# Four cross-attention layers with feed-forward, expert self-attention and gated memory fusion

A Trainium2 kernel in raw Bass, and a series of changes to it. Each change is traced through the code, then its result is given.

The kernel runs four layers over 8 batches of 100 tokens, and each layer attends to a context of 1444 keys. In an attention layer SP loads the context and queries of a batch, and in layer 0 its mask. TensorE makes queries, scores, transposes and products in the banks of `ps`, ScalarE and VectorE move them out, the queries and transposes as a rounded part and a remainder, and the Pool makes the low parts of the context and the diagonals. `plan` gives TensorE, ScalarE, VectorE and the Pool one list of query and score pieces to interleave with the current group's tiles, so the next group or batch is prepared while the present one finishes. Each kind of attention instruction has a semaphore in `A`, and `wait` turns layer, batch and index into a count that orders readers behind writers and buffer reuse behind last reads.

## The inputs

The reference program's inputs, by name, type and shape:

~~~text
x: float32 [8, 100, 256]
ctx_1024: float32 [8, 1444, 128]
pos_1xS: int32 [1, 100]
mask_BxS2_bk0: bool [8, 1444]
mask_BxS_ik0: int32 [8, 100]
L0_xattn_ln_q_g: float32 [256]
L0_xattn_ln_q_b: float32 [256]
L0_xattn_Wq: float32 [256, 1024]
L0_xattn_Wkv: float32 [128, 2048]
L0_xattn_Wo: float32 [1024, 256]
L0_xattn_attn_gate: float32 [1]
L0_xattn_ln_ff_g: float32 [256]
L0_xattn_ln_ff_b: float32 [256]
L0_xattn_W1: float32 [256, 1024]
L0_xattn_W2: float32 [1024, 256]
L0_xattn_ff_gate: float32 [1]
L1_xattn_ln_in_w: float32 [256]
L1_xattn_ln_post_attn_w: float32 [256]
L1_xattn_ln_post_cross_w: float32 [256]
L1_xattn_v_qkv: float32 [256, 768]
L1_xattn_l_qkv: float32 [256, 768]
L1_xattn_v_dense: float32 [256, 256]
L1_xattn_l_dense: float32 [256, 256]
L1_xattn_cq_w: float32 [256, 128]
L1_xattn_ckv_w: float32 [128, 256]
L1_xattn_cdense_w: float32 [128, 256]
L1_xattn_v_gate: float32 [256, 688]
L1_xattn_v_up: float32 [256, 688]
L1_xattn_v_down: float32 [688, 256]
L1_xattn_l_gate: float32 [256, 688]
L1_xattn_l_up: float32 [256, 688]
L1_xattn_l_down: float32 [688, 256]
L2_xattn_W_mem: float32 [256, 128]
L2_xattn_W_gate: float32 [256, 512]
L2_xattn_b_gate: float32 [256]
L2_xattn_norm_w: float32 [256]
L3_xattn_W_mem: float32 [256, 128]
L3_xattn_W_gate: float32 [256, 512]
L3_xattn_b_gate: float32 [256]
L3_xattn_norm_w: float32 [256]
~~~

## The kernel

This version passes the check below. Parts that the changes do not touch are left out, as marked.

~~~python
import numpy as np
import concourse.bass as bass
from concourse import mybir
from contextlib import ExitStack
FP32 = mybir.dt.float32
FP32R = mybir.dt.float32r
U8 = mybir.dt.uint8
I32 = mybir.dt.int32
ALU = mybir.AluOpType
ACT = mybir.ActivationFunctionType
AX = mybir.AxisListType
P = 128
B, S, D = 8, 100, 256
T = B * S
HALF = T // 2
C = D // P
SK, DM = 1444, 128
HEADS = 16
DH0 = 64
F0 = 1024
HD1, CHD1 = 16, 8
FF1 = 688
FC1 = -(-FF1 // P)
BIG = 3.0e38
FMAX = 3.4e38
CHUNKS = 12
FULL = 10
TAIL = (SK - FULL * P) // 2
assert FULL * P + 2 * TAIL == SK
def chunk_rows(c):
    return P if c < FULL else TAIL
def chunk_start(c):
    return c * P if c < FULL else FULL * P + (c - FULL) * TAIL
PIECES = [(0, 512), (512, 1024), (1024, SK)]
WIDE = dict(groups=[[128] * 4, [128] * 3, [128] * 3, [128, 128, 64]],
            q_pieces=[(0, 3), (3, 6), (6, 8), (8, 11), (11, 14), (14, 16)],
            tiles=[[c] for c in range(CHUNKS)], ring=3, item_slots=10, rb_slot=8)
NARROW = dict(groups=[[S]], q_pieces=[(0, 1)],
              tiles=[[0, 1, 2, 3], [4, 5, 6, 7], [8, 9], [10, 11]], ring=2, item_slots=3, rb_slot=3)
ATTS = [dict(WIDE, kind=0, c_pieces=2), dict(WIDE, kind=1, c_pieces=1),
        dict(NARROW, kind=2, c_pieces=1), dict(NARROW, kind=3, c_pieces=1)]
def head_at(n):
    return 2 * n if n < HEADS // 2 else 2 * n - HEADS + 1
LEAD = 1024
def batch_counts(a):
    nu = sum(len(g) for g in a["groups"])
    ng, nt, nq = len(a["groups"]), len(a["tiles"]), len(a["q_pieces"])
    return dict(raw_t=16, raw_n=32, raw_m=16 if a["kind"] == 0 else 0, q_in=16,
                t_hi=1, n_hi=1, t_lo=1, n_lo=1, bias=1 if a["kind"] == 0 else 0,
                qbd=1 if a["kind"] == 1 else 0, q_mm=nq, q_hi=nq, q_lo=nq,
                s_mm=3 * nu, s_neg=3 * nu, nmax=nu, p_exp=nu, rden=nu, diag=nu,
                t_mm=ng * nt, pt_hi=ng * nt, pt_lo=ng * nt, pv_mm=ng * nt,
                rb_mm=ng, rb_sb=ng, o_ev=ng, c_mm=a["c_pieces"], c_ev=a["c_pieces"])
COUNTS = [batch_counts(a) for a in ATTS]
STARTED_BY = dict(sync=["raw_t", "raw_n", "raw_m", "q_in"],
# ... lines 56 to 59 left out
def build_layers(nc, ins, out):
    ctx = ExitStack()
    with ctx:
        def sb(name, shape, dt=FP32):
            return ctx.enter_context(nc.sbuf_tensor(name, shape, dt))
        def sem(name):
            return ctx.enter_context(nc.semaphore(name))
# ... lines 67 to 95 left out
        ps = ctx.enter_context(nc.psum_tensor("ps", [P, 8, 512], FP32))
# ... lines 97 to 153 left out
        tt_one = big[:, T:2 * T].rearrange("p (b s) -> p b s", b=B)
        VEC = {n: k for k, n in enumerate(
            ["ln_q_g", "ln_q_b", "ln_ff_g", "ln_ff_b", "ln_in", "ln_cross", "ln_post", "n2", "n3", "b2", "b3"])}
        def vcol(name, c):
            return vec[:, 2 * VEC[name] + c:2 * VEC[name] + c + 1]
        A = {n: sem(n) for names in STARTED_BY.values() for n in names}
        passed = {n: sem(f"passed_{n}") for n in ("loads", "scores")}
        load_consts = sem("load_consts")
        load_x = sem("load_x")
        load_w0 = sem("load_w0")
        load_wo = sem("load_wo")
        load_w12 = sem("load_w12")
        load_qkv = sem("load_qkv")
        load_w1att = sem("load_w1att")
        load_d1 = sem("load_d1")
        load_rot = sem("load_rot")
        load_cd = sem("load_cd")
        load_gu = sem("load_gu")
        load_down = sem("load_down")
        load_w23 = sem("load_w23")
        consts = sem("consts")
        NORMS = ["q", "ff", "in", "cross", "post", "n2", "n3"]
        mean_mm = sem("mean_mm")
        centred = sem("centred")
        squared = sem("squared")
        var_mm = sem("var_mm")
        std_ok = sem("std_ok")
        norm_step = sem("norm_step")
        norm_ok = sem("norm_ok")
        gates_ok = sem("gates_ok")
        DENSE = ["q0", "o0", "f1", "f2", "qk", "rt", "vt", "d1", "cq", "cd", "gu", "dn", "g2", "g3"]
        mm = {n: sem(f"{n}_mm") for n in DENSE}
        ev = {n: sem(f"{n}_ev") for n in DENSE}
        rt_s = sem("rt_s")
        rt_c = sem("rt_c")
        xe_v = sem("xe_v")
        xe_l = sem("xe_l")
        gu_h = sem("gu_h")
        gu_silu = sem("gu_silu")
        pos_ok = sem("pos_ok")
        cossin_mm = sem("cossin_mm")
        cossin_ok = sem("cossin_ok")
        bias_zero = sem("bias_zero")
        gu_v = sem("gu_v")
        vm_step = sem("vm_step")
        wcv_step = sem("wcv_step")
        fuse = sem("fuse")
        rope = sem("rope")
        sa_in = [sem("sa_in_even"), sem("sa_in_odd")]
        sa_kbd = sem("sa_kbd")
        sa_s = sem("sa_s")
        sa_m = sem("sa_m")
        sa_x = sem("sa_x")
        sa_sub = sem("sa_sub")
        sa_e = sem("sa_e")
# ... lines 209 to 218 left out
        def at(l, name, i, j, k=0):
            n = COUNTS[l][name]
            return i * (2 * n) + (base[l][name] + j * n + k)
        def done(l, name):
            return base[l + 1][name]
        def wait(eng, l, name, i, j, k=0):
            eng.wait_ge(A[name], at(l, name, i, j, k))
        def carry_wait(eng, name):
            eng.sem_inc(passed[name], 1)
        def next_batch(i, j):
            return i, j + 1
        def plan(a, k, nxt):
            groups = a["groups"]
            last = k == len(groups) - 1
            if last and not nxt:
                return []
            ng = 0 if last else k + 1
            items = [("q", x) for x in range(len(a["q_pieces"]))] if last else []
            items += [("s", ng, u, j) for u in range(len(groups[ng])) for j in range(3)]
            n = len(items)
            return [(m * a["item_slots"] // n, it) for m, it in enumerate(items)]
        def unit_index(a, g, u):
            return sum(len(x) for x in a["groups"][:g]) + u
        def unit_col(a, g, u):
            return sum(sum(x) for x in a["groups"][:g]) + sum(a["groups"][g][:u])
        def slot_of(a, g, u, j):
            odd = (g if len(a["groups"]) > 1 else j) % 2
            return 4 * odd + u
        def q_cols(a, x):
            h0, h1 = a["q_pieces"][x]
            return h0 * S, h1 * S
        def q_need(a, col):
            return next(x + 1 for x in range(len(a["q_pieces"])) if q_cols(a, x)[1] >= min(col, q_cols(a, len(a["q_pieces"]) - 1)[1]))
        def s_cols(a):
            return P if a["kind"] < 2 else S
        block = ctx.enter_context(nc.Block())
        @block.sync
        def _(sp):
# ... lines 257 to 259 left out
            for dst, src in [(vec[:, :], ins["vec"]), (ident[:, :], ins["ident"]),
                             (hmask8[:, :], ins["hmask8"]), (hmask16[:, :], ins["hmask16"]),
                             (tgate[:, :], ins["gates"].partition_broadcast(P)),
                             (postab, ins["postab"]), (pos_i, ins["pos"].partition_broadcast(P)),
                             (tt_i, ins["tt"].partition_broadcast(P))]:
                sp.dma_start(dst, src).then_inc(load_consts, 16)
            sp.dma_start(wq, ins["wq"]).then_inc(load_w0, 16)
            sp.dma_start(wk0, ins["wk0"]).then_inc(load_w0, 16)
            sp.dma_start(wv0, ins["wv0"]).then_inc(load_w0, 16)
            def attention_loads(l):
                a = ATTS[l]
                with sp.Fori(0, B // 2) as i:
                    for j in range(2):
                        b = sp.snap(i * 2 + j)
                        wait(sp, l, "n_lo", i, j - 1, 1)
                        carry_wait(sp, "loads")
                        sp.dma_start(raw[:, 0:SK], ins["ctxT"][bass.ds(b, 1), :, :].rearrange("o p k -> p (o k)"))\
                          .then_inc(A["raw_t"], 16)
                        if l == 1:
                            wait(sp, l, "qbd", i, j - 1, 0)
                        else:
                            wait(sp, l, "q_mm", i, j - 1, 0)
                        carry_wait(sp, "loads")
                        if l == 0:
                            sp.dma_start(qb[:, j, :].rearrange("p (c t) -> p c t", c=8),
                                         big8[:, :, bass.ds(b * S, S)]).then_inc(A["q_in"], 16)
                        elif l == 1:
                            sp.dma_start(qb[:, j, 0:S], cq[:, bass.ds(b * S, S)]).then_inc(A["q_in"], 16)
                        else:
                            sp.dma_start(qb[:, j, 0:2 * S].rearrange("p (c t) -> p c t", c=C),
                                         x[:, :, bass.ds(b * S, S)]).then_inc(A["q_in"], 16)
                        if l == 0:
                            wait(sp, l, "bias", i, j - 1, 1)
                            carry_wait(sp, "loads")
                            sp.dma_start(mask_u8, ins["mask"][bass.ds(b, 1), :].rearrange("o k -> (o k)")
                                         .partition_broadcast(P)).then_inc(A["raw_m"], 16)
                        wait(sp, l, "t_lo", i, j, 1)
                        carry_wait(sp, "loads")
                        ctx_b = ins["ctx"][bass.ds(b, 1), :, :]
                        rawn = raw.rearrange("p (c d) -> p c d", c=CHUNKS)
                        sp.dma_start(rawn[:, 0:FULL, :], ctx_b[:, 0:FULL * P, :]
                                     .rearrange("o (c p) d -> p (o c) d", p=P)).then_inc(A["raw_n"], 16)
                        sp.dma_start(rawn[0:TAIL, FULL:CHUNKS, :], ctx_b[:, FULL * P:SK, :]
                                     .rearrange("o (c p) d -> p (o c) d", p=TAIL)).then_inc(A["raw_n"], 16)
            sp.wait_ge(ev["q0"], 16)
            attention_loads(0)
# ... lines 306 to 319 left out
            for e in range(2):
                sp.dma_start(wdn1[:, e, :, :], ins["dense1"][e]).then_inc(load_d1, 16)
            sp.wait_ge(rope, 16)
            sp.wait_ge(ev["vt"], 8)
            with sp.Fori(0, B // 2) as i:
                for j in range(2):
                    b = sp.snap(i * 2 + j)
                    sp.wait_ge(sa_ctt, i * 2 + (LEAD + j - 1))
                    carry_wait(sp, "loads")
                    sp.dma_start(qkb[:, j, :, :], qk[:, :, bass.ds(b * S, S)]).then_inc(sa_in[j], 16)
                    sp.dma_start(vb[:, j, :], vtok[:, bass.ds(b, 1), :].rearrange("p o d -> p (o d)"))\
                      .then_inc(sa_in[j], 16)
            sp.wait_ge(ev["cq"], 2)
            attention_loads(1)
            sp.wait_ge(A["t_mm"], done(1, "t_mm"))
            sp.dma_start(wcd, ins["wcd"]).then_inc(load_cd, 16)
            for g in range(2):
                for e in range(2):
# ... lines 338 to 343 left out
            for l in (2, 3):
# ... lines 345 to 349 left out
                sp.dma_start(wmemT, ins["wmemT"][l - 2]).then_inc(load_w23, 16)
                sp.dma_start(wgate, ins["wgate"][l - 2]).then_inc(load_w23, 16)
                if l == 2:
                    sp.wait_ge(ev["dn"], 4)
# ... lines 354 to 360 left out
        def _(pe):
# ... lines 362 to 364 left out
            def bank(t, m):
                return ps[:, 4 * t + m % 4, 0:HALF]
            def half(ap, t):
                return ap[:, t * HALF:(t + 1) * HALF]
            def norm(n, centre):
# ... lines 370 to 379 left out
                for t in range(2):
# ... lines 381 to 383 left out
                    last.then_inc(var_mm, 1)
            def dense(name, tiles, operands, ready):
                for t in range(2):
                    ready(t)
                    for m in range(tiles):
                        if m >= 4:
                            pe.wait_ge(ev[name], t * tiles + m - 3)
                        ops = operands(t, m)
                        rows = ops[0][0].shape[1]
                        for n, (w, v) in enumerate(ops):
                            last = pe.matmul(bank(t, m)[0:rows, :], w, v, start=n == 0, stop=n == len(ops) - 1)
                        last.then_inc(mm[name], 1)
            def attention(l):
# ... lines 397 to 400 left out
                def q_piece(i, j, xq):
                    p = j % 2
                    c0, c1 = q_cols(a, xq)
                    if xq < 3:
                        wait(pe, l, "s_neg", i, j - 1, 3 * nu - 3 + xq + 1)
                    else:
                        wait(pe, l, "q_lo", i, j, xq - 2)
                    if l == 1:
                        wait(pe, l, "qbd", i, j, 1)
                    elif xq == 0:
                        wait(pe, l, "q_in", i, j, 16)
                    dst = ps[:, xq % 3, :]
                    if l == 0:
                        h0, h1 = a["q_pieces"][xq]
                        for n in range(h0, h1):
                            h = head_at(n)
                            r = DH0 * (h % 2)
                            last = pe.matmul(dst[:, (n - h0) * S:(n - h0 + 1) * S], wk0[r:r + DH0, h // 2, :],
                                             qb[r:r + DH0, p, (h // 2) * S:(h // 2 + 1) * S], start=True, stop=True)
                    elif l == 1:
                        last = pe.matmul(dst[:, 0:c1 - c0], wck, qbd1[:, c0:c1], start=True, stop=True)
                    else:
                        for c in range(C):
                            last = pe.matmul(dst[:, 0:S], wmem[:, c, :], qb[:, p, c * S:(c + 1) * S],
                                             start=c == 0, stop=c == C - 1)
                    last.then_inc(A["q_mm"], 1)
                def s_piece(i, j, g, u, jj):
# ... lines 428 to 431 left out
                    if jj == 0:
                        wait(pe, l, "q_lo", i, j, q_need(a, col + m))
                    if n == 0:
                        wait(pe, l, "t_lo", i, j, 1)
                    if n < 3:
                        if nq == 1 and n > 0:
                            wait(pe, l, "s_neg", i, j - 1, 3 * nu - 3 + n + 1)
                        else:
                            wait(pe, l, "q_lo", i, j, nq if nq == 1 else nq - 3 + n + 1)
                    else:
                        wait(pe, l, "s_neg", i, j, n - 2)
                    k0, k1 = PIECES[jj]
                    dst = ps[0:m, jj, 0:k1 - k0]
# ... lines 445 to 447 left out
                def t_tile(i, j, k, c):
                    tt = k * nt + c
                    if c == 0:
                        wait(pe, l, "p_exp", i, j, unit_index(a, k, len(groups[k]) - 1) + 1)
                    wait(pe, l, "pt_lo", i, j, tt - ring + 1)
                    dst = ps[:, 3 + tt % ring, :]
                    off = 0
# ... lines 455 to 461 left out
                def pv_tile(i, j, k, c):
                    p = j % 2
                    tt = k * nt + c
                    if c == 0:
                        wait(pe, l, "n_lo", i, j, 1)
                        wait(pe, l, "o_ev", i, j, k)
                    wait(pe, l, "pt_lo", i, j, tt + 1)
                    w = sum(groups[k])
                    for n, ch in enumerate(tiles[c]):
# ... lines 471 to 476 left out
                def rb(i, j, k):
                    wait(pe, l, "diag", i, j, unit_index(a, k, len(groups[k]) - 1) + 1)
                    if k == 0:
                        wait(pe, l, "c_ev", i, j, 0)
# ... lines 481 to 488 left out
                def c_stage(i, j):
                    wait(pe, l, "o_ev", i, j, ngr)
                    for xc_ in range(a["c_pieces"]):
                        if xc_ == 0:
                            wait(pe, l, "rb_sb", i, j, ngr)
                        else:
                            wait(pe, l, "c_ev", i, j, xc_)
                        if l == 0:
                            for h in range(8 * xc_, 8 * xc_ + 8):
                                r, c = DH0 * (h % 2), (h // 2 - 4 * xc_) * S
                                n = next(n for n in range(HEADS) if head_at(n) == h)
                                last = pe.matmul(ps[r:r + DH0, 7, c:c + S], wv0[:, h * DH0:(h + 1) * DH0],
                                                 outT[:, n * S:(n + 1) * S], start=True, stop=True)
                        elif l == 1:
                            for h in range(HEADS):
                                last = pe.matmul(ps[:, 7, 0:S], wcvh[:, h, :], outT[:, h * S:(h + 1) * S],
                                                 start=h == 0, stop=h == HEADS - 1)
                        else:
                            for c in range(C):
                                last = pe.matmul(ps[:, 7, c * S:(c + 1) * S], wmemT[:, c * P:(c + 1) * P],
                                                 outT[:, 0:S], start=True, stop=True)
                        last.then_inc(A["c_mm"], 1)
                def item(i, j, it):
                    if it[0] == "q":
                        q_piece(i, j, it[1])
                    else:
                        s_piece(i, j, *it[1:])
                def step(i, j, k, nxt):
                    last = k == ngr - 1
                    items = plan(a, k, nxt)
# ... lines 519 to 547 left out
            def ready(t):
                pe.wait_ge(norm_ok, 2 * t + 2)
                if t == 0:
                    pe.wait_ge(load_w0, 48)
                    pe.wait_ge(cossin_ok, 1)
# ... lines 553 to 555 left out
            def ready(t):
                pe.wait_ge(A["c_ev"], done(0, "c_ev"))
                pe.wait_ge(load_wo, 16)
            dense("o0", 2, lambda t, m: [(wo[:, c, m * P:(m + 1) * P], half(big8[:, c, :], t)) for c in range(8)], ready)
            norm(1, True)
            def ready(t):
                pe.wait_ge(norm_ok, 4 + 2 * t + 2)
                pe.wait_ge(load_w12, 32)
            dense("f1", 8, lambda t, m: [(w1[:, c, m * P:(m + 1) * P], half(xn[:, c, :], t)) for c in range(C)], ready)
            def ready(t):
                pe.wait_ge(ev["f1"], 8 * t + 8)
            dense("f2", 2, lambda t, m: [(w2[:, c, m * P:(m + 1) * P], half(big8[:, c, :], t)) for c in range(8)], ready)
            norm(2, False)
            def experts(w, t, m, n=P):
                return [(w[:, e, c, m * P:m * P + n], half(xe[:, e, c, :], t)) for e in range(2) for c in range(C)]
            def ready(t):
                pe.wait_ge(xe_l, t + 1)
                pe.wait_ge(load_qkv, 48)
            dense("qk", 4, lambda t, m: experts(wqkv, t, m), ready)
            for b in range(B):
                if b % 4 == 0:
                    pe.wait_ge(ev["qk"], 4 * (b // 4) + 4)
                for n in range(4):
                    e, c = n // 2, n % 2
# ... lines 580 to 582 left out
            def ready(t):
                pe.wait_ge(ev["vt"], 4 * t + 4)
                pe.wait_ge(load_rot, 32)
            dense("rt", 4, lambda t, m: [(rot, half(qk[:, m, :], t))], ready)
            def sa_scores(i, j):
                p = j % 2
                pe.wait_ge(sa_kbd, i * 2 + (LEAD + j + 1))
                for n in range(4):
                    pe.wait_ge(sa_m, i * 8 + (LEAD + 4 * (j - 1) + n + 1))
                    last = pe.matmul(ps[0:S, n, 0:4 * S], qkb[:, p, n // 2, :], kbd[:, p, 4 * n:4 * n + 4, :],
                                     start=True, stop=True)
                    last.then_inc(sa_s, 1)
# ... lines 595 to 622 left out
            def ready(t):
                pe.wait_ge(xe_l, 2 + t + 1)
                pe.wait_ge(load_d1, 32)
            dense("d1", 2, lambda t, m: experts(wdn1, t, m), ready)
            norm(3, False)
            def ready(t):
                pe.wait_ge(norm_ok, 12 + 2 * t + 2)
# ... lines 630 to 634 left out
            def ready(t):
                pe.wait_ge(A["c_ev"], done(1, "c_ev"))
                pe.wait_ge(load_cd, 16)
# ... lines 638 to 672 left out
                def ready(t):
                    pe.wait_ge(A["c_ev"], done(l, "c_ev"))
# ... lines 675 to 678 left out
        def _(act):
# ... lines 680 to 684 left out
            def bank(t, m):
                return ps[:, 4 * t + m % 4, 0:HALF]
            def tok(ap, t):
                return ap[:, :, t * HALF:(t + 1) * HALF]
# ... lines 689 to 702 left out
            def x_ready(n, t):
                if n == 2:
                    act.wait_ge(ev["f2"], 2 * t + 2)
                elif n == 3:
                    act.wait_ge(ev["d1"], 2 * t + 2)
                elif n == 4:
                    act.wait_ge(ev["cd"], 2 * t + 2)
                else:
                    act.wait_ge(fuse, 4 * (n - 5) + 2 * t + 2)
            def attention(l):
# ... lines 713 to 715 left out
                scale = 1.0 if l < 2 else D ** -0.5
                def q_hi(i, j, xq):
                    wait(act, l, "q_mm", i, j, xq + 1)
                    c0, c1 = q_cols(a, xq)
                    act.activation(qhi[:, j % 2, c0:c1], ps[:, xq % 3, 0:c1 - c0], ACT.Copy, scale=scale)\
                       .then_inc(A["q_hi"], 1)
                def p_exp(i, j, g, u):
                    s = slot_of(a, g, u, j)
                    m = s_cols(a)
                    wait(act, l, "nmax", i, j, unit_index(a, g, u) + 1)
                    act.activation(wide[0:m, s, :], wide[0:m, s, :], ACT.Exp, bias=negmax[0:m, s:s + 1], scale=-1.0,
                                   accum_out=den[0:m, s:s + 1]).then_inc(A["p_exp"], 1)
                def pt_hi(i, j, k, c):
                    tt = k * nt + c
                    kr = chunk_rows(tiles[c][0])
                    w = sum(groups[k]) * len(tiles[c])
                    wait(act, l, "pv_mm", i, j, tt - ring + 1)
                    wait(act, l, "t_mm", i, j, tt + 1)
                    act.activation(pthi[0:kr, tt % ring, 0:w], ps[0:kr, 3 + tt % ring, 0:w], ACT.Copy)\
                       .then_inc(A["pt_hi"], 1)
                def rb_out(i, j, k):
                    g_par = (k if ngr > 1 else j) % 2
                    w = sum(groups[k])
                    wait(act, l, "o_ev", i, j, k - 1)
                    wait(act, l, "rb_mm", i, j, k + 1)
                    act.activation(rbc[:, g_par, 0:w], ps[:, 7, 0:w], ACT.Copy).then_inc(A["rb_sb"], 1)
# ... lines 742 to 753 left out
                def step(i, j, k, nxt):
                    last = k == ngr - 1
                    items = plan(a, k, nxt)
                    bi = next_batch(i, j) if last else (i, j)
                    for s in range(nt + 2):
                        if s < nt:
                            pt_hi(i, j, k, s)
                        for at_slot, it in items:
                            if at_slot == s and it[0] == "q":
                                q_hi(*bi, it[1])
                        for at_slot, it in items:
                            if at_slot == s - 1 and it[0] == "s" and it[3] == 2:
                                p_exp(*bi, it[1], it[2])
                        if s == a["rb_slot"] + 1:
                            rb_out(i, j, k)
                    if last:
                        c_out(i, j)
                for xq in range(len(a["q_pieces"])):
                    q_hi(0, 0, xq)
                for u in range(len(groups[0])):
                    p_exp(0, 0, 0, u)
                with act.Fori(0, B // 2 - 1) as i:
# ... lines 776 to 798 left out
            for t in range(2):
                for m in range(4):
                    act.wait_ge(mm["qk"], 4 * t + m + 1)
                    act.activation(qk[:, m, t * HALF:(t + 1) * HALF], bank(t, m), ACT.Copy).then_inc(ev["qk"], 1)
            for b in range(B):
                act.wait_ge(mm["vt"], b + 1)
                act.activation(vtok[:, b, :], ps[0:S, b, 0:D], ACT.Copy).then_inc(ev["vt"], 1)
            def sa_exp(i, j):
                act.wait_ge(sa_sub, i * 2 + (LEAD + j + 1))
                act.activation(sself[:, :, :], sself[:, :, :], ACT.Exp).then_inc(sa_e, 1)
            def sa_rest(i, j):
                for n in range(4):
                    act.wait_ge(sa_t, i * 8 + (4 * j + n + 1))
                    act.activation(ptself[:, 4 * n:4 * n + 4, :], ps[0:S, 4 + n % 2, 0:4 * S]
                                   .rearrange("p (h q) -> p h q", h=4), ACT.Copy).then_inc(sa_pt, 1)
                act.wait_ge(sa_ctt, i * 2 + (LEAD + j + 1))
                act.activation(ctxT[:, :, bass.ds((i * 2 + j) * S, S)],
                               ps[:, 7, 0:2 * S].rearrange("p (c t) -> p c t", c=C), ACT.Copy).then_inc(sa_out, 1)
# ... lines 817 to 845 left out
        def _(dve):
# ... lines 847 to 851 left out
            def chain(ins):
                steps[0] += 1
                ins.then_inc(norm_step, 1)
                dve.wait_ge(norm_step, steps[0])
            def bank(t, m):
                return ps[:, 4 * t + m % 4, 0:HALF]
            def tok(ap, t):
                return ap[:, :, t * HALF:(t + 1) * HALF]
            def both(ap):
                return ap.unsqueeze(1).to_broadcast([P, C, HALF])
            def norm(n, centre, g, bvec, dst=xn):
                if centre:
                    for t in range(2):
# ... lines 865 to 879 left out
            def residual(name, gcol=None):
                for t in range(2):
                    for m in range(C):
                        dve.wait_ge(mm[name], 2 * t + m + 1)
                        xs = x[:, m, t * HALF:(t + 1) * HALF]
                        if gcol is None:
                            dve.tensor_tensor(xs, bank(t, m), xs, ALU.add).then_inc(ev[name], 1)
                        else:
                            dve.scalar_tensor_tensor(xs, bank(t, m), tgate[:, gcol:gcol + 1], xs, ALU.mult, ALU.add)\
                               .then_inc(ev[name], 1)
            def expert_tokens(n, src, src_ready):
                for t in range(2):
                    src_ready(t)
                    dve.tensor_tensor(tok(xe[:, 0, :, :], t), tok(src, t), both(vm[:, t * HALF:(t + 1) * HALF]), ALU.mult)\
                       .then_inc(xe_v, 1)
            def attention(l):
# ... lines 896 to 900 left out
                def t_hi(i, j):
                    wait(dve, l, "s_mm", i, j - 1, 0)
                    wait(dve, l, "raw_t", i, j, 16)
                    dve.tensor_copy(thi[:, j % 2, :], raw[:, 0:SK]).then_inc(A["t_hi"], 1)
                def n_hi(i, j):
                    wait(dve, l, "pv_mm", i, j - 1, 0)
                    wait(dve, l, "raw_n", i, j, 32)
                    dve.tensor_copy(nhi[:, j % 2, :, :], raw.rearrange("p (c d) -> p c d", c=CHUNKS)).then_inc(A["n_hi"], 1)
                def make_bias(i, j):
                    if l == 0:
                        wait(dve, l, "raw_m", i, j, 16)
                        dve.tensor_scalar(bias[:, j % 2, :], mask_u8, BIG, -BIG, ALU.mult, ALU.add)\
                           .then_inc(A["bias"], 1)
                def q_lo(i, j, xq):
                    c0, c1 = q_cols(a, xq)
                    wait(dve, l, "q_hi", i, j, xq + 1)
                    dve.scalar_tensor_tensor(qlo[:, j % 2, c0:c1], ps[:, xq % 3, 0:c1 - c0], scale,
                                             qhi[:, j % 2, c0:c1].bitcast(FP32), ALU.mult, ALU.subtract)\
                       .then_inc(A["q_lo"], 1)
                def s_neg(i, j, g, u, jj):
                    n = 3 * unit_index(a, g, u) + jj
                    s = slot_of(a, g, u, j)
                    m = s_cols(a)
                    k0, k1 = PIECES[jj]
                    if n == 0 and l > 0 and isinstance(i, int) and i == 0:
                        dve.wait_ge(bias_zero, l)
                    if jj == 0 and u == 0:
                        if n == 0 and l == 0:
                            wait(dve, l, "bias", i, j, 1)
                        wait(dve, l, "t_mm", i, j, (g - 1) * nt)
                    wait(dve, l, "s_mm", i, j, n + 1)
                    carry_wait(dve, "scores")
                    dve.tensor_tensor_reduce(out=wide[0:m, s, k0:k1], in0=ps[0:m, jj, 0:k1 - k0],
                                             in1=bias[0:m, j % 2 if l == 0 else 0, k0:k1], scale=-1.0, scalar=FMAX,
                                             op0=ALU.add, op1=ALU.min, accum_out=negmin3[0:m, s, jj:jj + 1])\
                       .then_inc(A["s_neg"], 1)
                def nmax(i, j, g, u):
                    s = slot_of(a, g, u, j)
                    m = s_cols(a)
                    wait(dve, l, "s_neg", i, j, 3 * unit_index(a, g, u) + 3)
                    dve.tensor_reduce(negmax[0:m, s:s + 1], negmin3[0:m, s, :], AX.X, ALU.min).then_inc(A["nmax"], 1)
                def rden(i, j, g, u):
                    s = slot_of(a, g, u, j)
                    m = s_cols(a)
                    wait(dve, l, "p_exp", i, j, unit_index(a, g, u) + 1)
                    dve.reciprocal(rdn[0:m, s:s + 1], den[0:m, s:s + 1]).then_inc(A["rden"], 1)
                def pt_lo(i, j, k, c):
                    tt = k * nt + c
                    kr = chunk_rows(tiles[c][0])
                    w = sum(groups[k]) * len(tiles[c])
                    wait(dve, l, "pt_hi", i, j, tt + 1)
                    dve.tensor_tensor(ptlo[0:kr, tt % ring, 0:w], ps[0:kr, 3 + tt % ring, 0:w],
                                      pthi[0:kr, tt % ring, 0:w].bitcast(FP32), ALU.subtract).then_inc(A["pt_lo"], 1)
                def o_ev(i, j, k):
                    g_par = (k if ngr > 1 else j) % 2
                    w = sum(groups[k])
                    c0 = unit_col(a, k, 0)
                    if k == 0:
                        wait(dve, l, "c_mm", i, j, 0)
                    wait(dve, l, "rb_sb", i, j, k + 1)
                    wait(dve, l, "pv_mm", i, j, (k + 1) * nt)
                    dve.tensor_tensor(outT[:, c0:c0 + w], ps[:, 6, 0:w], rbc[:, g_par, 0:w], ALU.mult)\
                       .then_inc(A["o_ev"], 1)
                def step(i, j, k, nxt):
                    last = k == ngr - 1
                    items = plan(a, k, nxt)
                    bi = next_batch(i, j) if last else (i, j)
                    nb = next_batch(i, j)
                    for s in range(nt + 2):
                        for at_slot, it in items:
                            if at_slot == s:
                                if it[0] == "q":
                                    q_lo(*bi, it[1])
                                else:
                                    s_neg(*bi, *it[1:])
                                    if it[3] == 2:
                                        nmax(*bi, it[1], it[2])
                        if s < nt:
                            pt_lo(i, j, k, s)
                        for at_slot, it in items:
                            if at_slot == s - 2 and it[0] == "s" and it[3] == 2:
                                rden(*bi, it[1], it[2])
                        if nxt and ngr > 1:
                            if k == 0 and s == 3:
                                t_hi(*nb)
# ... lines 986 to 992 left out
                    o_ev(i, j, k)
                def step_narrow(i, j, nxt):
                    nb = next_batch(i, j)
                    if nxt:
                        t_hi(*nb)
                    step(i, j, 0, nxt)
                    if nxt:
                        n_hi(*nb)
# ... lines 1001 to 1066 left out
            def sa_norm(i, j):
# ... lines 1068 to 1074 left out
                dve.tensor_tensor(ctok.rearrange("p (h d) -> p h d", h=HEADS),
                                  ps[0:S, 6, 0:D].rearrange("p (h d) -> p h d", h=HEADS),
                                  srec.unsqueeze(2).to_broadcast([S, HEADS, HD1]), ALU.mult).then_inc(sa_ct, 1)
            smax, ssum, srec = rstat[0:S, 0:16], rstat[0:S, 16:32], rstat[0:S, 32:48]
            with dve.Fori(0, B // 2) as i:
# ... lines 1080 to 1117 left out
        def _(pool):
# ... lines 1119 to 1142 left out
            def tok(ap, t):
                return ap[:, :, t * HALF:(t + 1) * HALF]
            def expert_tokens(n, src):
                for t in range(2):
                    pool.wait_ge(xe_v, 2 * n + t + 1)
                    pool.tensor_tensor(tok(xe[:, 1, :, :], t), tok(src, t), tok(xe[:, 0, :, :], t), ALU.subtract)\
                        .then_inc(xe_l, 1)
            def attention(l):
                a = ATTS[l]
                groups = a["groups"]
                ngr = len(groups)
                def t_lo(i, j):
                    wait(pool, l, "t_hi", i, j, 1)
                    pool.tensor_tensor(tlo[:, j % 2, :], raw[:, 0:SK], thi[:, j % 2, :].bitcast(FP32), ALU.subtract)\
                        .then_inc(A["t_lo"], 1)
                def n_lo(i, j):
                    wait(pool, l, "n_hi", i, j, 1)
                    pool.tensor_tensor(nlo[:, j % 2, :, :], raw.rearrange("p (c d) -> p c d", c=CHUNKS),
                                       nhi[:, j % 2, :, :].bitcast(FP32), ALU.subtract).then_inc(A["n_lo"], 1)
                def make_qbd(i, j):
                    if l == 1:
                        wait(pool, l, "q_mm", i, j, 0)
                        wait(pool, l, "q_in", i, j, 16)
                        pool.tensor_tensor(qbd1.rearrange("p (h q) -> p h q", h=HEADS),
                                           qb[:, j % 2, 0:S].unsqueeze(1).to_broadcast([P, HEADS, S]),
                                           hmask16[:, :].unsqueeze(2).to_broadcast([P, HEADS, S]), ALU.mult)\
                            .then_inc(A["qbd"], 1)
                def make_diag(i, j, g, u):
                    s = slot_of(a, g, u, j)
                    m = s_cols(a)
                    if u == 0:
                        wait(pool, l, "rb_mm", i, j, g)
                    wait(pool, l, "rden", i, j, unit_index(a, g, u) + 1)
                    pool.tensor_tensor(diag[0:m, u, 0:m], ident[0:m, 0:m], rdn[0:m, s:s + 1].to_broadcast([m, m]),
                                       ALU.mult).then_inc(A["diag"], 1)
                def step(i, j, k, nxt):
                    last = k == ngr - 1
                    if nxt and k == 0:
                        t_lo(*next_batch(i, j))
                    if nxt and k == 2:
                        make_qbd(*next_batch(i, j))
                    for _, it in plan(a, k, nxt):
                        if it[0] == "s" and it[3] == 2:
                            make_diag(*(next_batch(i, j) if last else (i, j)), it[1], it[2])
                    if nxt and k == min(1, ngr - 1):
                        n_lo(*next_batch(i, j))
                make_qbd(0, 0)
                t_lo(0, 0)
                n_lo(0, 0)
                for u in range(len(groups[0])):
                    make_diag(0, 0, 0, u)
                with pool.Fori(0, B // 2 - 1) as i:
                    for j in range(2):
                        for k in range(ngr):
                            step(i, j, k, True)
                for j in range(2):
                    for k in range(ngr):
                        step(B // 2 - 1, j, k, j == 0)
            attention(0)
            expert_tokens(0, xn)
            def make_kbd(i, j):
                pool.wait_ge(sa_in[j], i * 32 + 32)
                for c in range(C):
                    ins_ = pool.tensor_tensor(kbd[:, j, 8 * c:8 * c + 8, :],
                                              qkb[:, j, 2 + c, :].unsqueeze(1).to_broadcast([P, 8, S]),
                                              hmask8[:, :].unsqueeze(2).to_broadcast([P, 8, S]), ALU.mult)
                ins_.then_inc(sa_kbd, 1)
            with pool.Fori(0, B // 2) as i:
# ... lines 1211 to 1216 left out
            pool.tensor_copy(watt[:, 0:16 * (P + CHD1)].rearrange("p (h n) -> p h n", h=HEADS)[:, :, 0:CHD1],
                             wcv.rearrange("p (h d) -> p h d", h=HEADS)).then_inc(wcv_ok, 1)
            pool.wait_ge(ev["cq"], 2)
            pool.memset(bias[:, 0, :], 0.0).then_inc(bias_zero, 1)
# ... lines 1221 to 1242 left out
def _columns(v):
    return v.reshape(C, P).T
def _chunks(w):
    return w.reshape(-1, P, w.shape[1]).transpose(1, 0, 2)
def _constants():
    f = np.float32
    d = np.arange(P) % HD1
    rot = np.zeros((P, P), f)
    rot[(np.arange(P) // HD1) * HD1 + (d + HD1 // 2) % HD1, np.arange(P)] = 1
    inv = (f(1.0) / f(10000.0) ** (np.arange(0, HD1, 2).astype(f) / f(HD1))).astype(f)
    ang = np.outer(np.arange(S).astype(f), inv).astype(f)[:, d % (HD1 // 2)]
    sign = np.where(d < HD1 // 2, f(-1), f(1))
    return dict(
        ident=np.eye(P, dtype=f), rot=rot, postab=np.concatenate([np.cos(ang), np.sin(ang) * sign], 1).astype(f),
        hmask8=(np.arange(P)[:, None] // HD1 == np.arange(8)[None]).astype(f),
        hmask16=(np.arange(P)[:, None] // CHD1 == np.arange(HEADS)[None]).astype(f),
        causal=np.where(np.tril(np.ones((S, S), bool)), f(0), f(-BIG)).astype(f))
def kernel(**inputs):
    import concourse.bacc as bacc
    from concourse.bass_utils import run_bass_kernel_spmd
    g = {k: np.asarray(v) for k, v in inputs.items()}
    g0 = lambda k: g["L0_xattn_" + k]
    g1 = lambda k: g["L1_xattn_" + k]
    ctx = g["ctx_1024"]
    wkv, ckv = g0("Wkv"), g1("ckv_w")
    vec = [g0("ln_q_g"), g0("ln_q_b"), g0("ln_ff_g"), g0("ln_ff_b"), g1("ln_in_w"), g1("ln_post_cross_w"),
           g1("ln_post_attn_w"), g["L2_xattn_norm_w"], g["L3_xattn_norm_w"], g["L2_xattn_b_gate"], g["L3_xattn_b_gate"]]
    f = np.float32
    arrays = dict(
        xT=g["x"].reshape(T, D).T.reshape(C, P, T).transpose(1, 0, 2), ctx=ctx, ctxT=ctx.transpose(0, 2, 1),
        mask=g["mask_BxS2_bk0"], tt=g["mask_BxS_ik0"].reshape(T), pos=g["pos_1xS"].reshape(S),
        vec=np.concatenate([_columns(v) for v in vec] + [np.arange(P, dtype=f)[:, None], np.zeros((P, 1), f)], 1),
        gates=np.concatenate([g0("attn_gate"), g0("ff_gate")]),
        wq=_chunks(g0("Wq")), wk0=_chunks(wkv[:, :F0].T), wv0=wkv[:, F0:], wo=_chunks(g0("Wo")),
        w1=_chunks(g0("W1")), w2=_chunks(g0("W2")),
        qkv=np.stack([_chunks(g1("v_qkv")), _chunks(g1("l_qkv"))]),
        dense1=np.stack([_chunks(g1("v_dense")), _chunks(g1("l_dense"))]),
        wcq=_chunks(g1("cq_w")), wck=ckv[:, :DM].T, wcv=ckv[:, DM:], wcd=g1("cdense_w"),
        gu=np.stack([np.stack([_chunks(g1(e + k)) for e in ("v_", "l_")]) for k in ("gate", "up")]),
        down=np.stack([g1("v_down"), g1("l_down")]),
        wmem=np.stack([_chunks(g[f"L{n}_xattn_W_mem"]) for n in (2, 3)]),
        wmemT=np.stack([g[f"L{n}_xattn_W_mem"].T for n in (2, 3)]),
        wgate=np.stack([_chunks(g[f"L{n}_xattn_W_gate"].T) for n in (2, 3)]),
        **_constants())
    nc = bacc.Bacc("TRN2", target_bir_lowering=False, num_devices=1)
    maps, aps = {}, {}
    for n, v in arrays.items():
        maps["in_" + n] = np.ascontiguousarray(v)
        aps[n] = nc.dram_tensor("in_" + n, v.shape, mybir.dt.from_np(v.dtype), kind="ExternalInput").ap()
    out = nc.dram_tensor("out_xT", (P, C, T), FP32, kind="ExternalOutput").ap()
# ... lines 1293 to 1297 left out
~~~

## The check

Each version is built for the chip and then run in the instruction-level simulator with its race detector on. The run must end, and the outputs must be finite and agree with the reference within bounds. A version can fail by a data race (a PSUM bank conflict among them), a semaphore race, a deadlock, NaN or inf, wrong values, a read of memory that it has not written, or a refusal by the build. The simulator fills memory that was never written with NaN and refuses most reads of bytes that still belong to an earlier tile.

## Change 1, to the kernel above

~~~diff
--- before.py
+++ after.py
@@ -172,7 +172,6 @@
         load_down = sem("load_down")
         load_w23 = sem("load_w23")
         consts = sem("consts")
-        NORMS = ["q", "ff", "in", "cross", "post", "n2", "n3"]
         mean_mm = sem("mean_mm")
         centred = sem("centred")
         squared = sem("squared")
@@ -185,7 +184,6 @@
         mm = {n: sem(f"{n}_mm") for n in DENSE}
         ev = {n: sem(f"{n}_ev") for n in DENSE}
         rt_s = sem("rt_s")
-        rt_c = sem("rt_c")
         xe_v = sem("xe_v")
         xe_l = sem("xe_l")
         gu_h = sem("gu_h")
@@ -230,11 +228,13 @@
         def plan(a, k, nxt):
             groups = a["groups"]
             last = k == len(groups) - 1
-            if last and not nxt:
-                return []
             ng = 0 if last else k + 1
-            items = [("q", x) for x in range(len(a["q_pieces"]))] if last else []
-            items += [("s", ng, u, j) for u in range(len(groups[ng])) for j in range(3)]
+            items = [("s", ng, u, j) for u in range(len(groups[ng])) for j in range(3)] if nxt or not last else []
+            q_items = [("q", x) for x in range(len(a["q_pieces"]))] if nxt else []
+            if last and len(groups) == 1:
+                items = q_items + items
+            elif k == len(groups) - 2:
+                items += q_items
             n = len(items)
             return [(m * a["item_slots"] // n, it) for m, it in enumerate(items)]
         def unit_index(a, g, u):
~~~

The change has `plan` list the wide layers' `q` items after the scores in the step before the last instead of in the last step, and drops `NORMS` and `rt_c`. Two things are to be checked: whether `make_qbd` writes `qbd1` in time for the moved `q` items without a circular wait, and whether `q_piece`, `q_hi` and `q_lo` name the same batch for each item.

On the Pool, `make_qbd(*next_batch(i, j))` runs at `k == 2`. For batch b + 1 it waits for 6(b + 1) counts of `q_mm`, six for each batch up to b, and for its own `q_in`, which SP issues behind `n_lo` of batch b and an earlier `qbd`. Layer 1's `q_piece` waits on `qbd`, and the counts that `make_qbd` needs come from earlier steps, so no circle closes there.

At `k == 2` the list now holds nine `s` items of group 3 and six `q` items. `last` is false, so `bi` is `(i, j)` in `q_hi` and `q_lo`, and `item(i, j, it)` hands one pair to `s_piece` and `q_piece`, the pair the scores need. In batch 0 of layer 0, `q_piece(0, 0, 0)` waits for only 16 counts of `q_in` and reads half 0 of `qb` a second time.

SP loads batch 2 into that half behind `wait(sp, l, "q_mm", i, j - 1, 0)`. At i = 1, j = 0 this asks for 12 − 6 = 6 counts, which batch 0's first six pieces supply. Nothing orders that DMA against the repeated read: a data race on `qb`.

Verdict: it fails with a data race.

Result: the version failed with a data race.

~~~text
RaceCondition: Single-core race (core 0)
READ(work) without proper synchronization with prior op WRITE(work) that updates q_in to 1072, but this READ only waited on q_in >= 1056. The prior op is SDMA packets on HWDGE queue of SP (qSPDynamicHW) engines 0,1,2,3,4,5,6,7,8,9,10,11,12,13,14,15 (#23 on engine 0).
Prior Instruction I-97 :  SP DMACopy out=[dt.float32@work_set+7560:[[9160, 128], [100, 8], [1, 100]]] in=[dt.float32@big_set:R[SP_tmp_95][[6400, 128], [800, 8], [1, 100]]] queue=qSPDynamicHW mode=Copy oob_is_err=True cce_op=AluOpType.bypass single_packet=False ant_dge_precooked=False  update:S[q_in]+=16
[cut]
~~~

## Change 2, to the kernel above

~~~diff
--- before.py
+++ after.py
@@ -270,16 +270,14 @@
                 a = ATTS[l]
                 with sp.Fori(0, B // 2) as i:
                     for j in range(2):
-                        b = sp.snap(i * 2 + j)
+                        b = i * 2 + j
                         wait(sp, l, "n_lo", i, j - 1, 1)
-                        carry_wait(sp, "loads")
                         sp.dma_start(raw[:, 0:SK], ins["ctxT"][bass.ds(b, 1), :, :].rearrange("o p k -> p (o k)"))\
                           .then_inc(A["raw_t"], 16)
                         if l == 1:
                             wait(sp, l, "qbd", i, j - 1, 0)
                         else:
                             wait(sp, l, "q_mm", i, j - 1, 0)
-                        carry_wait(sp, "loads")
                         if l == 0:
                             sp.dma_start(qb[:, j, :].rearrange("p (c t) -> p c t", c=8),
                                          big8[:, :, bass.ds(b * S, S)]).then_inc(A["q_in"], 16)
@@ -290,7 +288,6 @@
                                          x[:, :, bass.ds(b * S, S)]).then_inc(A["q_in"], 16)
                         if l == 0:
                             wait(sp, l, "bias", i, j - 1, 1)
-                            carry_wait(sp, "loads")
                             sp.dma_start(mask_u8, ins["mask"][bass.ds(b, 1), :].rearrange("o k -> (o k)")
                                          .partition_broadcast(P)).then_inc(A["raw_m"], 16)
                         wait(sp, l, "t_lo", i, j, 1)
@@ -1270,7 +1267,7 @@
     f = np.float32
     arrays = dict(
         xT=g["x"].reshape(T, D).T.reshape(C, P, T).transpose(1, 0, 2), ctx=ctx, ctxT=ctx.transpose(0, 2, 1),
-        mask=g["mask_BxS2_bk0"], tt=g["mask_BxS_ik0"].reshape(T), pos=g["pos_1xS"].reshape(S),
+        mask=g["mask_BxS2_bk0"].view(np.uint8), tt=g["mask_BxS_ik0"].reshape(T), pos=g["pos_1xS"].reshape(S),
         vec=np.concatenate([_columns(v) for v in vec] + [np.arange(P, dtype=f)[:, None], np.zeros((P, 1), f)], 1),
         gates=np.concatenate([g0("attn_gate"), g0("ff_gate")]),
         wq=_chunks(g0("Wq")), wk0=_chunks(wkv[:, :F0].T), wv0=wkv[:, F0:], wo=_chunks(g0("Wo")),
~~~

The change uses `i * 2 + j` without `sp.snap`, removes `carry_wait` before the `raw_t`, `q_in` and `raw_m` loads, and passes the mask as `uint8`. Two things are to be checked: whether each load into `raw`, `qb` and `mask_u8` is still held by the `wait` before it, and whether `b` has the right value in every slice that uses it.

`carry_wait` is `eng.sem_inc(passed[name], 1)`: it adds one and waits for nothing. The `wait` lines stay. Counted above the layer's base, batch b's `raw_t` load waits for b counts of `n_lo`, the last readers of `raw` in earlier batches. Its `q_in` load waits until batch b − 2, the last user of half j of `qb`, has been read, through `q_mm` or, in layer 1, `qbd`. The mask load waits for b counts of `bias`, each posted when `make_bias` has read `mask_u8`. The Trainium skill's DMA page places such waits on the issuing sequencer, before dispatch, so each load is still held.

`i` runs from 0 to 3 and j over 0 and 1, so `i * 2 + j` gives 0 to 7 within the iteration that uses it, and `bass.ds(b * S, S)` ends at 800 = `T`. ScalarE already slices with `bass.ds((i * 2 + j) * S, S)`, the same unsnapped expression. SP's queue cannot cast, so the mask already came at one byte per key, and `.view(np.uint8)` keeps those bytes.

Verdict: it passes the check.

Result: the version passed the check.

## Change 3, to the kernel above

~~~diff
--- before.py
+++ after.py
@@ -34,9 +34,9 @@
 PIECES = [(0, 512), (512, 1024), (1024, SK)]
 WIDE = dict(groups=[[128] * 4, [128] * 3, [128] * 3, [128, 128, 64]],
             q_pieces=[(0, 3), (3, 6), (6, 8), (8, 11), (11, 14), (14, 16)],
-            tiles=[[c] for c in range(CHUNKS)], ring=3, item_slots=10, rb_slot=8)
+            tiles=[[c] for c in range(CHUNKS)], ring=3, item_slots=8, c_slot=3, rb_slot=8)
 NARROW = dict(groups=[[S]], q_pieces=[(0, 1)],
-              tiles=[[0, 1, 2, 3], [4, 5, 6, 7], [8, 9], [10, 11]], ring=2, item_slots=3, rb_slot=3)
+              tiles=[[0, 1, 2, 3], [4, 5, 6, 7], [8, 9], [10, 11]], ring=2, item_slots=3, c_slot=1, rb_slot=3)
 ATTS = [dict(WIDE, kind=0, c_pieces=2), dict(WIDE, kind=1, c_pieces=1),
         dict(NARROW, kind=2, c_pieces=1), dict(NARROW, kind=3, c_pieces=1)]
 def head_at(n):
@@ -172,7 +172,6 @@
         load_down = sem("load_down")
         load_w23 = sem("load_w23")
         consts = sem("consts")
-        NORMS = ["q", "ff", "in", "cross", "post", "n2", "n3"]
         mean_mm = sem("mean_mm")
         centred = sem("centred")
         squared = sem("squared")
@@ -185,7 +184,6 @@
         mm = {n: sem(f"{n}_mm") for n in DENSE}
         ev = {n: sem(f"{n}_ev") for n in DENSE}
         rt_s = sem("rt_s")
-        rt_c = sem("rt_c")
         xe_v = sem("xe_v")
         xe_l = sem("xe_l")
         gu_h = sem("gu_h")
~~~

The change lowers the wide `item_slots` from 10 to 8, adds `c_slot` entries, and removes `NORMS` and `rt_c`. Two things are to be checked: whether the engines, with the items of `plan` in their new slots, still reach every wait in an order that has no cycle, and whether no remaining code depends on `NORMS` or `rt_c`.

Every compute engine calls the same `plan`, whose list order is unchanged; only slots move. In the last wide step 6 + 12 = 18 items take slots `m * 8 // 18`: the pieces 0, 0, 0, 1, 1, 2 and the scores 2 to 7. The other steps spread nine items over 0 to 7.

Piece `xq` from 3 on waits for `q_lo` count `xq - 2`, score n below 3 of a new batch for `q_lo` count n + 4, and later scores for `s_neg` count n − 2. Each names the item three before it. Three items span 24 / 18 = 1.33 or 24 / 9 = 2.67 slots, so that item lies in an earlier slot or step. ScalarE runs `p_exp` one slot after an item and VectorE `rden` two slots after; 7 + 2 = 9 is below `nt + 2` = 14. All waits lead backwards, and no cycle forms.

The starting kernel has no `c_slot` key, so its unchanged code does not index one. Norms go by number, as in `norm(2, False)`, and the rotary product signals through `mm["rt"]` in `dense`, without either deleted name.

Verdict: it passes the check.

Result: the version passed the check.

## Change 4, to the kernel above

~~~diff
--- before.py
+++ after.py
@@ -172,7 +172,6 @@
         load_down = sem("load_down")
         load_w23 = sem("load_w23")
         consts = sem("consts")
-        NORMS = ["q", "ff", "in", "cross", "post", "n2", "n3"]
         mean_mm = sem("mean_mm")
         centred = sem("centred")
         squared = sem("squared")
@@ -185,7 +184,6 @@
         mm = {n: sem(f"{n}_mm") for n in DENSE}
         ev = {n: sem(f"{n}_ev") for n in DENSE}
         rt_s = sem("rt_s")
-        rt_c = sem("rt_c")
         xe_v = sem("xe_v")
         xe_l = sem("xe_l")
         gu_h = sem("gu_h")
@@ -970,7 +968,7 @@
                         for at_slot, it in items:
                             if at_slot == s:
                                 if it[0] == "q":
-                                    q_lo(*bi, it[1])
+                                    q_lo(*nb, it[1])
                                 else:
                                     s_neg(*bi, *it[1:])
                                     if it[3] == 2:
@@ -1179,7 +1177,7 @@
                     last = k == ngr - 1
                     if nxt and k == 0:
                         t_lo(*next_batch(i, j))
-                    if nxt and k == 2:
+                    if nxt and k == 1:
                         make_qbd(*next_batch(i, j))
                     for _, it in plan(a, k, nxt):
                         if it[0] == "s" and it[3] == 2:
~~~

The change gives `q_lo` the batch `nb` instead of `bi`, runs `make_qbd` at `k == 1` instead of `k == 2`, and drops `NORMS` and `rt_c`. Two things are to be checked: whether every `q` item that `plan` gives belongs to the next batch, and whether the earlier `make_qbd` overwrites `qbd1` only after its last read and without a circular wait on `q_in`.

`plan` puts `q` items in the list only `if last`, and in that step returns nothing when no batch follows. In VectorE's `step`, `last` makes `bi` equal to `next_batch(i, j)`, which is also how `nb` is set. Every `q_lo` therefore receives the batch it had.

For batch b + 1, `make_qbd` waits for 6(b + 1) counts of `q_mm` above the base. Six per batch come from `last.then_inc(A["q_mm"], 1)`, so batch b's sixth piece, the last read of `qbd1`, is complete before the overwrite. Those pieces belong to the last step of batch b − 1, or for batch 0 to the part before the loop, ahead of `k == 1` of batch b.

It also waits for `q_in` of batch b + 1. SP issues that load behind b + 1 counts of `n_lo` and b counts of `qbd`, which the Pool posted for batches up to b and up to b − 1. The Pool's `n_lo` for batch b + 1 now follows `make_qbd`, but SP places `q_in` ahead of the `raw_n` loads and ahead of their wait on `t_lo`. No wait leads back to the Pool's current instruction, so there is no circle.

Verdict: it passes the check.

Result: the version passed the check.
